# A change to a kernel

A Trainium2 kernel in Tile for eight cores. Each change is traced through the code before it is run; then its result is given, and at the end why.

## The inputs

From the reference program:

~~~python
kernel_name = 'mk_decoder_preln_d1_seqx_r4_60fcab'
~~~

The reference program's inputs, by name, type and shape, before any split over the cores:

~~~text
x: bfloat16 [2, 1024, 256]
ctx_768: bfloat16 [2, 77, 192]
L0_attn_Wq: bfloat16 [256, 256]
L0_attn_Wk: bfloat16 [256, 256]
L0_attn_Wv: bfloat16 [256, 256]
L0_attn_Wo: bfloat16 [256, 256]
L0_attn_last_k_init: bfloat16 [63, 16, 16]
L0_attn_last_v_init: bfloat16 [63, 16, 16]
L0_xattn_w_q: bfloat16 [256, 1024]
L0_xattn_w_k: bfloat16 [192, 1024]
L0_xattn_w_v: bfloat16 [192, 1024]
L0_xattn_w_out: bfloat16 [1024, 256]
L0_xattn_b_out: bfloat16 [256]
L0_ffn_shared_w1: bfloat16 [256, 1024]
L0_ffn_shared_b1: bfloat16 [1024]
L0_ffn_shared_w2: bfloat16 [1024, 256]
L0_ffn_shared_b2: bfloat16 [256]
L0_ffn_router_w: bfloat16 [256, 8]
L0_ffn_router_b: bfloat16 [8]
L0_ffn_exp_w1: bfloat16 [8, 256, 1024]
L0_ffn_exp_b1: bfloat16 [8, 1024]
L0_ffn_exp_w2: bfloat16 [8, 1024, 256]
L0_ffn_exp_b2: bfloat16 [8, 256]
~~~

## The kernel

This version passes the check below. Lines that stand in the diff are not repeated here, as marked.

~~~python
import concourse.bass as bass
import concourse.tile as tile
# ... lines 3 to 8 stand in the diff
PSUM = bass.MemoryType.PSUM
NEG = -1e30
def input_shard_spec():
    return {}
def kernel(tc, ins, outs):
    nc = tc.nc
    out = outs[0]
# ... lines 16 to 52 stand in the diff
            nc.sync.dma_start(out=t[:], in_=src.partition_broadcast(128))
            return t
        bo_bc = bcast_row("bo_bc", ins["L0_xattn_b_out"][:], 256)
        sb2_bc = bcast_row("sb2_bc", ins["L0_ffn_shared_b2"][:], 256)
# ... lines 57 to 67 stand in the diff
        nc.sync.dma_start(out=sw2[:], in_=ins["L0_ffn_shared_w2"][:, :].rearrange("(k p) f -> p k f", p=128))
        ew1, ew2 = [], []
        for e in range(8):
            a = cst.tile([128, 2, 1024], BF, name=f"ew1_{e}")
            b = cst.tile([128, 8, 256], BF, name=f"ew2_{e}")
            nc.sync.dma_start(out=a[:], in_=ins["L0_ffn_exp_w1"][e, :, :].rearrange("(k p) f -> p k f", p=128))
            nc.sync.dma_start(out=b[:], in_=ins["L0_ffn_exp_w2"][e, :, :].rearrange("(k p) f -> p k f", p=128))
            ew1.append(a)
            ew2.append(b)
        ones = cst.tile([128, 128], BF, name="ones")
        nc.gpsimd.memset(ones[:], 1.0)
# ... lines 79 to 94 stand in the diff
            nc.vector.tensor_copy(maskQ[:, i, :], pt[:, 0:128])
        mhalf = cst.tile([128, 1], F32, name="mhalf")
        nc.gpsimd.memset(mhalf[:], -0.5)
        fsel = cst.tile([128, 8], F32, name="fsel")
        nc.vector.memset(fsel[:], 0.0)
        nc.vector.memset(fsel[:, 0:1], 1.0)
        nc.vector.memset(fsel[:, 4:5], 1.0)
        pid_v = nc.vector.partition_id()
        flag = cst.tile([128, 1], F32, name="flag")
        nc.vector.tensor_copy(flag[:], fsel[:, bass.ds(pid_v, 1)])
        nflag = cst.tile([128, 1], F32, name="nflag")
        nc.vector.tensor_scalar(nflag[:], flag[:], -1.0, 1.0, op0=ALU.mult, op1=ALU.add)
        bsel = cst.tile([128, 8], F32, name="bsel")
        nc.vector.memset(bsel[:, 0:4], 0.0)
# ... lines 109 to 121 stand in the diff
                for o in range(2):
                    nc.tensor.transpose(pt[:, k * 256 + o * 128:k * 256 + o * 128 + 128],
                                        wqkvo[n][:, o, k * 128:(k + 1) * 128], ident[:])
            if n in ("Wq", "Wk"):
                for k in range(2):
                    src = pt[:, k * 256:(k + 1) * 256].rearrange("p (h d) -> p h d", d=16)
                    if n == "Wq":
                        nc.scalar.activation(wT[n][:, k, :, 0:16], src, ACT.Copy, scale=0.25)
                    else:
# ... lines 131 to 140 stand in the diff
            mv = rot.tile([128, 2], F32, tag="mv", name=f"mv_{name}")
            rs = rot.tile([128, 1], F32, tag="rs", name=f"rs_{name}")
            nc.vector.bn_stats(st[0:np_, :], src)
            nc.vector.bn_aggr(mv[0:np_, :], st[0:np_, :])
            nc.vector.tensor_scalar(rs[0:np_, :], mv[0:np_, 1:2], 1e-5, None, op0=ALU.add)
            nc.gpsimd.tensor_tensor(rs[0:np_, :], rs[0:np_, :], mhalf[0:np_, :], ALU.pow)
# ... lines 147 to 158 stand in the diff
            nc.tensor.transpose(ptv[:, k, 0:64], xnh[:, k * 128:(k + 1) * 128], ident[0:64, 0:64])
            for t in range(2):
# ... lines 161 to 178 stand in the diff
                    j = jj * 4 + j4
                    for k in range(2):
# ... lines 181 to 187 stand in the diff
                for k in range(2):
                    nc.tensor.matmul(pv[0:77, :], lhsT=ctxT[:, k, 0:77], rhs=wv2[:, k, jj * 512:(jj + 1) * 512],
                                     start=(k == 0), stop=(k == 1))
# ... lines 191 to 198 stand in the diff
                nc.tensor.matmul(pq[:, 0:256], lhsT=wT["Wq"][:, k, 4 * i:4 * i + 4, :].rearrange("p a b -> p (a b)"),
                                 rhs=xnT[:, k, 64:320], start=(k == 0), stop=(k == 1))
            nc.scalar.copy(QT[:, i, :], pq[:, 0:256])
            pk = bank(f"pk{i}")
            for k in range(2):
                nc.tensor.matmul(pk[:, 0:320], lhsT=wT["Wk"][:, k, 4 * i:4 * i + 4, :].rearrange("p a b -> p (a b)"),
                                 rhs=xnT[:, k, :], start=(k == 0), stop=(k == 1))
            nc.tensor.matmul(pk[:, 0:64], lhsT=kinit_p[0:63, 4 * i:4 * i + 4, :].rearrange("p a b -> p (a b)"),
                             rhs=shf[0:63, 0:64], start=False, stop=True, skip_group_check=True)
# ... lines 208 to 214 stand in the diff
                nc.tensor.matmul(pv[:, 0:256], lhsT=xnT[:, k, 64 * b:64 * b + 128], rhs=wT["Wv"][:, k, :],
                                 start=(k == 0), stop=(k == 1 and b > 0))
            if b == 0:
# ... lines 218 to 226 stand in the diff
            for r in range(4):
                bk = bank(f"s1_{t}{r}")
                nc.tensor.matmul(bk[:], lhsT=ident[:], rhs=maskQ[:].rearrange("p a b -> p (a b)"), start=True, stop=True,
                                 skip_group_check=True)
                s1.append(bk)
            for i in range(4):
                for u in range(2):
                    b = 2 * t + u
                    for r in range(4):
                        nc.tensor.matmul(s1[r][64 * u:64 * u + 64, 128 * i:128 * i + 128],
# ... lines 237 to 250 stand in the diff
                nc.tensor.matmul(bk[:], lhsT=ident[:], rhs=maskT[:].rearrange("p a b -> p (a b)"), start=True, stop=True,
                                 skip_group_check=True)
                for i in range(4):
                    nc.tensor.matmul(bk[:, 128 * i:128 * i + 128], lhsT=negm[:, r, i:i + 1].to_broadcast([128, 128]),
                                     rhs=ident[:], start=False, stop=True, skip_group_check=True)
                s2.append(bk)
            for i in range(4):
                for u in range(2):
                    b = 2 * t + u
                    for r in range(4):
                        nc.tensor.matmul(s2[r][:, 128 * i + 64 * u:128 * i + 64 * u + 64],
                                         lhsT=KT[32 * r:32 * r + 32, i, 64 * b:64 * b + 128],
                                         rhs=QT[32 * r:32 * r + 32, i, 64 * b:64 * b + 64],
                                         start=False, stop=True, skip_group_check=True)
            for r in range(4):
                nc.scalar.activation(PT[:, r].rearrange("p i u q -> p (i u q)"), s2[r][:], ACT.Exp)
            V["PT", t] = PT
        def a_out(t):
            PT = V["PT", t]
            po = bank(f"po{t}")
            pov = po[:, 0:272].rearrange("p (h d) -> p h d", d=17)
            for r in range(4):
                for i in range(4):
                    h = 4 * i + r
                    for u in range(2):
                        nc.tensor.matmul(pov[64 * u:64 * u + 64, h, :], lhsT=PT[:, r, i, u, :], rhs=VA[2 * t + u][:, h, :],
                                         start=True, stop=True, skip_group_check=True)
            V["pov", t] = pov
        def a_norm(t):
# ... lines 280 to 286 stand in the diff
            ao = V["ao", t]
            pt = bankh(f"pt_ao{t}")
# ... lines 289 to 295 stand in the diff
            aoT = V["aoT", t]
            py = bank(f"py{t}")
            nc.tensor.matmul(py[:, 0:256], lhsT=ident[:], rhs=xb[:, t, :], start=True, stop=False)
            for k in range(2):
                nc.tensor.matmul(py[:, 0:256], lhsT=aoT[:, k, :], rhs=wT["Wo"][:, k, :], start=False, stop=(k == 1))
# ... lines 301 to 315 stand in the diff
            xn_ = V["xn" + tag, t]
            pt = bankh(f"pt_xn{tag}{t}")
            for k in range(2):
# ... lines 319 to 325 stand in the diff
                    j = jj * 4 + j4
                    for k in range(2):
                        nc.tensor.matmul(pq[:, j4 * 128:(j4 + 1) * 128], lhsT=wq2[:, k, j * 128:(j + 1) * 128],
                                         rhs=xn2T[:, k, 128 * t:128 * t + 128], start=(k == 0), stop=(k == 1))
                dst = QT2[:, jj * 4:(jj + 1) * 4, :].rearrange("p a b -> p (a b)")
                if jj == 0:
                    nc.scalar.activation(dst, pq[:], ACT.Copy, scale=0.125)
                else:
                    nc.vector.tensor_scalar(dst, pq[:], 0.125, None, op0=ALU.mult)
# ... lines 335 to 341 stand in the diff
                    j = jj * 4 + j4
                    for r in range(2):
                        nc.tensor.matmul(s1[r][:, j4 * 128:j4 * 128 + 77], lhsT=QT2[64 * r:64 * r + 64, j, :],
                                         rhs=KT2[64 * r:64 * r + 64, j, 0:77], start=True, stop=True, skip_group_check=True)
                for r in range(2):
                    nc.vector.tensor_reduce(out=negm[:, r, jj * 4:jj * 4 + 4],
                                            in_=s1[r][:].rearrange("p (j k) -> p j k", j=4)[:, :, 0:77],
                                            axis=AX.X, op=ALU.max, negate=True)
# ... lines 350 to 356 stand in the diff
                    for j4 in range(4):
                        j = jj * 4 + j4
                        nc.tensor.matmul(s2[r][:, j4 * 128:(j4 + 1) * 128], lhsT=negm[:, r, j:j + 1].to_broadcast([128, 128]),
                                         rhs=ident[:], start=(j4 == 0), stop=True, skip_group_check=True)
                for j4 in range(4):
                    j = jj * 4 + j4
                    for r in range(2):
                        nc.tensor.matmul(s2[r][:, j4 * 128:(j4 + 1) * 128], lhsT=KT2[64 * r:64 * r + 64, j, :],
                                         rhs=QT2[64 * r:64 * r + 64, j, :], start=False, stop=True, skip_group_check=True)
                for r in range(2):
                    nc.scalar.activation(P2[:, r, jj * 4:jj * 4 + 4, :].rearrange("p a b -> p (a b)"), s2[r][0:77, :], ACT.Exp)
            V["P2", t] = P2
# ... lines 369 to 376 stand in the diff
            pov = po[:, 0:260].rearrange("p (h d) -> p h d", d=65)
            for hh in range(4):
                h = 4 * g + hh
                nc.tensor.matmul(pov[:, hh, :], lhsT=P2[:, h % 2, h // 2, :], rhs=VA2[:, h, :], start=True, stop=True,
                                 skip_group_check=True)
            nc.vector.reciprocal(rc2[:], pov[:, :, 64])
            nc.vector.tensor_tensor(ao2[:, 4 * g:4 * g + 4, :], pov[:, :, 0:64],
                                    rc2[:].unsqueeze(2).to_broadcast([128, 4, 64]), ALU.mult)
        def b_tr(t, g):
            ao2, ao2T = V["ao2", t], V["ao2T", t]
            ao2f = ao2[:].rearrange("p h d -> p (h d)")
            pt = bankh(f"pt_ao2{t}{g}")
            for j in range(4):
                nc.tensor.transpose(pt[:, j * 128:(j + 1) * 128], ao2f[:, (4 * g + j) * 128:(4 * g + j + 1) * 128], ident[:])
            nc.scalar.copy(ao2T[:, 4 * g:4 * g + 4, :].rearrange("p a b -> p (a b)"), pt[:, 0:512])
        def b_proj(t):
            ao2T = V["ao2T", t]
            hi, lo = V["hl", t]
            py = bank(f"py2_{t}")
            nc.tensor.matmul(py[:, 0:256], lhsT=ident[:], rhs=hi[:], start=True, stop=False)
            nc.tensor.matmul(py[:, 0:256], lhsT=ident[:], rhs=lo[:], start=False, stop=False)
            for j in range(8):
                nc.tensor.matmul(py[:, 0:256], lhsT=ao2T[:, j, :], rhs=wo2[:, j, :], start=False, stop=(j == 7))
            V["x3", t] = py
# ... lines 401 to 406 stand in the diff
                nc.tensor.matmul(pr[:, 0:8], lhsT=xn3T[:, k, 128 * t:128 * t + 128], rhs=rw[:, k, :], start=(k == 0), stop=(k == 1))
            lg = rot.tile([128, 8], F32, tag="lg", name=f"lg{t}")
# ... lines 409 to 427 stand in the diff
        a_probs(1)
        for f in (a_out, a_norm, a_tr, a_proj):
            f(0)
            f(1)
        for t in range(2):
            ln_a(t, V["x2", t][:, 0:256], "b")
        ln_b(0, xn2T, "b")
        b_q(0)
        a_keep(0)
        ln_b(1, xn2T, "b")
        b_scores(0)
        b_q(1)
        a_keep(1)
        b_probs(0)
        b_scores(1)
        b_out(0, 0)
        b_out(0, 1)
        b_tr(0, 0)
        b_probs(1)
        b_out(0, 2)
        b_out(0, 3)
        b_tr(0, 1)
        b_proj(0)
        ln_a(0, V["x3", 0][:, 0:256], "c")
        b_keep(0)
        b_out(1, 0)
        b_out(1, 1)
        b_tr(1, 0)
        ln_b(0, xn3T, "c")
        b_out(1, 2)
        b_out(1, 3)
        b_tr(1, 1)
        b_proj(1)
        router(0)
        ln_a(1, V["x3", 1][:, 0:256], "c")
# ... lines 463 to 509 stand in the diff
            cc.wait_inc(recv, 16, acquire=[every[:]])
# ... lines 511 to 513 stand in the diff
~~~

## The check

Each version is built for the chip and then run in the instruction-level simulator with its race detector on. The run must end, and the outputs must be finite and agree with the reference within bounds. A version can fail by a data race, a semaphore race, a deadlock, NaN or inf, wrong values, a read of memory that it has not written, or a refusal by the build. The simulator fills memory that was never written with NaN and refuses most reads of bytes that still belong to an earlier tile. Tile gives a tile its slot at its first write; tiles of one tag take their slots in the order in which the code first writes them, while other ready work may be reordered; a deadlock over slots is found when the kernel is built.

## Change 1, to the kernel above

~~~diff
--- before.py
+++ after.py
@@ -3,6 +3,10 @@
 from concourse import mybir
 F32 = mybir.dt.float32
 BF = mybir.dt.bfloat16
+FP16 = mybir.dt.float16
+I32 = mybir.dt.int32
+U32 = mybir.dt.uint32
+ET = mybir.EngineType
 ACT = mybir.ActivationFunctionType
 ALU = mybir.AluOpType
 AX = mybir.AxisListType
@@ -16,37 +20,40 @@
     x_d = ins["x"][:, :, :].flatten_outer_dims()
     with tc.tile_pool(name="cst", bufs=1) as cst, \
          tc.tile_pool(name="wk", bufs=1) as wk, \
-         tc.tile_pool(name="rot", bufs=3) as rot, \
-         tc.tile_pool(name="psum", bufs=8, space=PSUM) as psum:
+         tc.tile_pool(name="rot", bufs=3) as rot:
+        ab_cm = tc.tile_pool(name="ab", bufs=1)
+        ab = ab_cm.__enter__()
+        psum_cm = tc.tile_pool(name="psum", bufs=8, space=PSUM)
+        psum = psum_cm.__enter__()
         def bank(name="bk"):
             return psum.tile([128, 512], F32, tag="b", name=name)
         def bankh(name="bh"):
             return psum.tile([128, 1024], BF, tag="b", name=name)
-        wqkvo = {n: cst.tile([128, 2, 256], BF, name=f"ld{n}") for n in ("Wq", "Wk", "Wv", "Wo")}
+        wqkvo = {n: ab.tile([128, 2, 256], BF, name=f"ld{n}") for n in ("Wq", "Wk", "Wv", "Wo")}
         def load_w(eng, n):
             eng.dma_start(out=wqkvo[n][:], in_=ins[f"L0_attn_{n}"][:, :].rearrange("(t p) d -> p t d", p=128))
         load_w(nc.scalar, "Wq")
         load_w(nc.scalar, "Wk")
-        kinit = cst.tile([64, 256], BF, name="kinit")
-        vinit = cst.tile([64, 256], BF, name="vinit")
+        kinit = ab.tile([64, 256], BF, name="kinit")
+        vinit = ab.tile([64, 256], BF, name="vinit")
         pid = nc.sync.partition_id()
-        xb = cst.tile([128, 2, 256], BF, name="xb")
+        xb = ab.tile([128, 2, 256], BF, name="xb")
         nc.sync.dma_start(out=xb[:], in_=x_d[bass.ds(pid * 256, 256), :].rearrange("(t p) d -> p t d", p=128))
-        xh = cst.tile([64, 256], BF, name="xh")
+        xh = ab.tile([64, 256], BF, name="xh")
         nc.sync.dma_start(out=xh[:], in_=x_d[bass.ds(((pid + 7) % 8) * 256 + 192, 64), :])
         nc.sync.dma_start(out=kinit[0:63, :], in_=ins["L0_attn_last_k_init"][:, :, :].rearrange("w h d -> w (h d)"))
         load_w(nc.sync, "Wv")
         nc.sync.dma_start(out=vinit[0:63, :], in_=ins["L0_attn_last_v_init"][:, :, :].rearrange("w h d -> w (h d)"))
         load_w(nc.sync, "Wo")
-        ctx2 = cst.tile([77, 2, 192], BF, name="ctx2")
+        ctx2 = ab.tile([77, 2, 192], BF, name="ctx2")
         nc.sync.dma_start(out=ctx2[:], in_=ins["ctx_768"][:, :, :].rearrange("b s c -> s b c"))
-        wk2 = cst.tile([96, 2, 1024], BF, name="wk2")
-        wv2 = cst.tile([96, 2, 1024], BF, name="wv2")
+        wk2 = ab.tile([96, 2, 1024], BF, name="wk2")
+        wv2 = ab.tile([96, 2, 1024], BF, name="wv2")
         nc.sync.dma_start(out=wk2[:], in_=ins["L0_xattn_w_k"][:, :].rearrange("(k p) o -> p k o", p=96))
         nc.sync.dma_start(out=wv2[:], in_=ins["L0_xattn_w_v"][:, :].rearrange("(k p) o -> p k o", p=96))
-        wq2 = cst.tile([128, 2, 1024], BF, name="wq2")
+        wq2 = ab.tile([128, 2, 1024], BF, name="wq2")
         nc.sync.dma_start(out=wq2[:], in_=ins["L0_xattn_w_q"][:, :].rearrange("(k p) o -> p k o", p=128))
-        wo2 = cst.tile([128, 8, 256], BF, name="wo2")
+        wo2 = ab.tile([128, 8, 256], BF, name="wo2")
         nc.sync.dma_start(out=wo2[:], in_=ins["L0_xattn_w_out"][:, :].rearrange("(k p) o -> p k o", p=128))
         def bcast_row(name, src, n):
             t = cst.tile([128, n], BF, name=name)
@@ -57,11 +64,13 @@
         rb_bc = bcast_row("rb_bc", ins["L0_ffn_router_b"][:], 8)
         rw = cst.tile([128, 2, 8], BF, name="rw")
         nc.sync.dma_start(out=rw[:], in_=ins["L0_ffn_router_w"][:, :].rearrange("(k p) e -> p k e", p=128))
-        b1row = cst.tile([72, 128], BF, name="b1row")
-        nc.sync.dma_start(out=b1row[0:64, :], in_=ins["L0_ffn_exp_b1"][:, :].rearrange("e (t p) -> (e t) p", p=128))
-        nc.sync.dma_start(out=b1row[64:72, :], in_=ins["L0_ffn_shared_b1"][:].rearrange("(t p) -> t p", p=128))
-        b2e = cst.tile([8, 256], BF, name="b2e")
-        nc.sync.dma_start(out=b2e[:], in_=ins["L0_ffn_exp_b2"][:, :])
+        b1blk = cst.tile([128, 9, 128], BF, name="b1blk")
+        nc.gpsimd.memset(b1blk[:], 0.0)
+        b2e = cst.tile([128, 256], BF, name="b2e")
+        nc.gpsimd.memset(b2e[:], 0.0)
+        nc.sync.dma_start(out=b1blk[0:8, 0:8, :], in_=ins["L0_ffn_exp_b1"][:, :].rearrange("e (t p) -> t e p", p=128))
+        nc.sync.dma_start(out=b1blk[0:8, 8, :], in_=ins["L0_ffn_shared_b1"][:].rearrange("(t p) -> t p", p=128))
+        nc.sync.dma_start(out=b2e[0:8, :], in_=ins["L0_ffn_exp_b2"][:, :])
         sw1 = cst.tile([128, 2, 1024], BF, name="sw1")
         sw2 = cst.tile([128, 8, 256], BF, name="sw2")
         nc.sync.dma_start(out=sw1[:], in_=ins["L0_ffn_shared_w1"][:, :].rearrange("(k p) f -> p k f", p=128))
@@ -79,16 +88,16 @@
         ident = cst.tile([128, 128], BF, name="ident")
         nc.gpsimd.affine_select(out=ident[:], in_=ones[:], pattern=[[-1, 128]], compare_op=ALU.is_equal,
                                 fill=0.0, base=0, channel_multiplier=1)
-        shift = cst.tile([128, 128], BF, name="shift")
+        shift = ab.tile([128, 128], BF, name="shift")
         nc.gpsimd.affine_select(out=shift[:], in_=ones[:], pattern=[[-1, 128]], compare_op=ALU.is_equal,
                                 fill=0.0, base=1, channel_multiplier=1)
-        maskT = cst.tile([128, 8, 64], BF, name="maskT")
+        maskT = ab.tile([128, 8, 64], BF, name="maskT")
         nc.gpsimd.memset(maskT[:], 0.0)
         nc.gpsimd.affine_select(out=maskT[:], in_=maskT[:], pattern=[[0, 8], [-1, 64]], compare_op=ALU.is_ge,
                                 fill=NEG, base=-1, channel_multiplier=1)
         nc.gpsimd.affine_select(out=maskT[:], in_=maskT[:], pattern=[[0, 8], [1, 64]], compare_op=ALU.is_ge,
                                 fill=NEG, base=64, channel_multiplier=-1)
-        maskQ = cst.tile([128, 4, 128], BF, name="maskQ")
+        maskQ = ab.tile([128, 4, 128], BF, name="maskQ")
         pt = bankh("pt_mask")
         nc.tensor.transpose(pt[:, 0:128], maskT[:, 0:2, :].rearrange("p a b -> p (a b)"), ident[:])
         for i in range(4):
@@ -109,13 +118,29 @@
         nc.vector.memset(bsel[:, 4:8], 1.0)
         bfl = cst.tile([128, 1], F32, name="bfl")
         nc.vector.tensor_copy(bfl[:], bsel[:, bass.ds(pid_v, 1)])
+        lstrict = cst.tile([128, 128], BF, name="lstrict")
+        pat = cst.tile([128, 8, 256], BF, name="pat")
+        iota = cst.tile([128, 512], FP16, name="iota")
+        iota1 = cst.tile([128, 256], FP16, name="iota1")
+        iota8 = cst.tile([128, 8], F32, name="iota8")
+        ones8 = cst.tile([128, 8], F32, name="ones8")
+        def route_consts():
+            nc.gpsimd.affine_select(out=lstrict[:], in_=ones[:], pattern=[[1, 128]], compare_op=ALU.is_gt,
+                                    fill=0.0, base=0, channel_multiplier=-1)
+            nc.gpsimd.memset(pat[:], 1.0)
+            nc.gpsimd.affine_select(out=pat[:], in_=pat[:], pattern=[[-1, 8], [0, 256]], compare_op=ALU.is_equal,
+                                    fill=0.0, base=0, channel_multiplier=1)
+            nc.gpsimd.iota(iota1[:], pattern=[[1, 256]], base=1, channel_multiplier=0, allow_small_or_imprecise_dtypes=True)
+            nc.gpsimd.iota(iota[:], pattern=[[1, 512]], base=1, channel_multiplier=0, allow_small_or_imprecise_dtypes=True)
+            nc.gpsimd.iota(iota8[:], pattern=[[1, 8]], base=0, channel_multiplier=0, allow_small_or_imprecise_dtypes=True)
+            nc.gpsimd.memset(ones8[:], 1.0)
         wT = {}
         for n in ("Wq", "Wk"):
-            t = cst.tile([128, 2, 16, 32], BF, name=f"T{n}")
+            t = ab.tile([128, 2, 16, 32], BF, name=f"T{n}")
             nc.vector.memset(t[:], 0.0)
             wT[n] = t
         for n in ("Wv", "Wo"):
-            wT[n] = cst.tile([128, 2, 256], BF, name=f"T{n}")
+            wT[n] = ab.tile([128, 2, 256], BF, name=f"T{n}")
         for n in ("Wq", "Wk", "Wv", "Wo"):
             pt = bankh(f"pt_{n}")
             for k in range(2):
@@ -131,10 +156,10 @@
                         nc.vector.tensor_copy(wT[n][:, k, :, 0:16], src)
             else:
                 nc.scalar.copy(wT[n][:].rearrange("p a b -> p (a b)"), pt[:, 0:512])
-        kinit_p = cst.tile([64, 16, 32], BF, name="kinit_p")
+        kinit_p = ab.tile([64, 16, 32], BF, name="kinit_p")
         nc.gpsimd.memset(kinit_p[:], 0.0)
         nc.gpsimd.tensor_copy(kinit_p[0:63, :, 0:16], kinit[0:63, :].rearrange("p (h d) -> p h d", d=16))
-        shf = cst.tile([64, 128], BF, name="shf")
+        shf = ab.tile([64, 128], BF, name="shf")
         nc.vector.tensor_scalar(shf[:], shift[0:64, :], flag[0:64, :], None, op0=ALU.mult)
         def layernorm(src, dst, np_, name, extra=None):
             st = rot.tile([128, 6], F32, tag="st", name=f"st_{name}")
@@ -147,12 +172,12 @@
             if extra is not None:
                 nc.vector.tensor_mul(rs[0:np_, :], rs[0:np_, :], extra)
             nc.vector.tensor_scalar(dst, src, mv[0:np_, 0:1], rs[0:np_, :], op0=ALU.subtract, op1=ALU.mult)
-        xn = wk.tile([128, 2, 256], BF, name="xn")
-        xnh = wk.tile([64, 256], BF, name="xnh")
+        xn = ab.tile([128, 2, 256], BF, name="xn")
+        xnh = ab.tile([64, 256], BF, name="xnh")
         for t in range(2):
             layernorm(xb[:, t, :], xn[:, t, :], 128, f"a{t}")
         layernorm(xh[:], xnh[:], 64, "ah", extra=nflag[0:64, :])
-        xnT = wk.tile([128, 2, 320], BF, name="xnT")
+        xnT = ab.tile([128, 2, 320], BF, name="xnT")
         pt = bankh("pt_xn")
         ptv = pt[:, 0:640].rearrange("p (k n) -> p k n", k=2)
         for k in range(2):
@@ -161,18 +186,18 @@
                 nc.tensor.transpose(ptv[:, k, 64 + t * 128:192 + t * 128], xn[:, t, k * 128:(k + 1) * 128], ident[:])
         nc.vector.tensor_copy(xnT[:], ptv)
         def ctx_prep():
-            ctxs = wk.tile([77, 192], BF, name="ctxs")
+            ctxs = ab.tile([77, 192], BF, name="ctxs")
             nbfl = cst.tile([128, 1], F32, name="nbfl")
             nc.vector.tensor_scalar(nbfl[:], bfl[:], -1.0, 1.0, op0=ALU.mult, op1=ALU.add)
             nc.gpsimd.tensor_scalar(ctxs[:], ctx2[:, 0, :], nbfl[0:77, :], None, op0=ALU.mult)
             nc.vector.scalar_tensor_tensor(ctxs[:], ctx2[:, 1, :], bfl[0:77, :], ctxs[:], op0=ALU.mult, op1=ALU.add)
-            ctxT = wk.tile([96, 2, 128], BF, name="ctxT")
+            ctxT = ab.tile([96, 2, 128], BF, name="ctxT")
             nc.gpsimd.memset(ctxT[:], 0.0)
             pt = bankh("pt_ctx")
             for k in range(2):
                 nc.tensor.transpose(pt[0:96, k * 128:k * 128 + 77], ctxs[:, k * 96:(k + 1) * 96], ident[0:77, 0:77])
             nc.vector.tensor_copy(ctxT[:, :, 0:77], pt[0:96, 0:256].rearrange("p (k n) -> p k n", k=2)[:, :, 0:77])
-            KT2 = wk.tile([128, 8, 128], BF, name="KT2")
+            KT2 = ab.tile([128, 8, 128], BF, name="KT2")
             for jj in range(2):
                 pk = bank(f"pk2_{jj}")
                 for j4 in range(4):
@@ -181,7 +206,7 @@
                         nc.tensor.matmul(pk[:, j4 * 128:(j4 + 1) * 128], lhsT=wk2[:, k, j * 128:(j + 1) * 128], rhs=ctxT[:, k, :],
                                          start=(k == 0), stop=(k == 1))
                 nc.scalar.copy(KT2[:, jj * 4:(jj + 1) * 4, :].rearrange("p a b -> p (a b)"), pk[:])
-            VA2 = wk.tile([77, 16, 65], BF, name="VA2")
+            VA2 = ab.tile([77, 16, 65], BF, name="VA2")
             nc.gpsimd.memset(VA2[:, :, 64:65], 1.0)
             for jj in range(2):
                 pv = bank(f"pv2_{jj}")
@@ -191,8 +216,8 @@
                 nc.scalar.copy(VA2[:, jj * 8:(jj + 1) * 8, 0:64], pv[0:77, :].rearrange("p (h d) -> p h d", d=64))
             return KT2, VA2
         KT2, VA2 = ctx_prep()
-        QT = wk.tile([128, 4, 256], BF, name="QT")
-        KT = wk.tile([128, 4, 320], BF, name="KT")
+        QT = ab.tile([128, 4, 256], BF, name="QT")
+        KT = ab.tile([128, 4, 320], BF, name="KT")
         for i in range(4):
             pq = bank(f"pq{i}")
             for k in range(2):
@@ -208,7 +233,7 @@
             nc.vector.tensor_copy(KT[:, i, :], pk[:, 0:320])
         VA = []
         for b in range(4):
-            va = wk.tile([128, 16, 17], BF, name=f"va{b}")
+            va = ab.tile([128, 16, 17], BF, name=f"va{b}")
             nc.gpsimd.memset(va[:, :, 16:17], 1.0)
             pv = bank(f"pv{b}")
             for k in range(2):
@@ -218,9 +243,8 @@
                 nc.tensor.matmul(pv[:, 0:256], lhsT=shf[0:63, :], rhs=vinit[0:63, :], start=False, stop=True)
             nc.scalar.copy(va[:, :, 0:16], pv[:, 0:256].rearrange("p (h d) -> p h d", d=16))
             VA.append(va)
-        xn2T = wk.tile([128, 2, 256], BF, name="xn2T")
+        xn2T = ab.tile([128, 2, 256], BF, name="xn2T")
         xn3T = wk.tile([128, 2, 256], BF, name="xn3T")
-        comb = wk.tile([128, 2, 8], F32, name="comb")
         V = {}
         def a_scores(t):
             s1 = []
@@ -237,14 +261,14 @@
                                          lhsT=QT[32 * r:32 * r + 32, i, 64 * b:64 * b + 64],
                                          rhs=KT[32 * r:32 * r + 32, i, 64 * b:64 * b + 128],
                                          start=False, stop=True, skip_group_check=True)
-            negm = wk.tile([128, 4, 4], BF, name=f"negm{t}")
+            negm = ab.tile([128, 4, 4], BF, name=f"negm{t}")
             for r in range(4):
                 nc.vector.tensor_reduce(out=negm[:, r, :], in_=s1[r][:].rearrange("p (i k) -> p i k", i=4), axis=AX.X,
                                         op=ALU.max, negate=True)
             V["negm", t] = negm
         def a_probs(t):
             negm = V["negm", t]
-            PT = wk.tile([128, 4, 4, 2, 64], BF, name=f"PT{t}")
+            PT = ab.tile([128, 4, 4, 2, 64], BF, name=f"PT{t}")
             s2 = []
             for r in range(4):
                 bk = bank(f"s2_{t}{r}")
@@ -280,7 +304,7 @@
             pov = V["pov", t]
             rc = rot.tile([128, 16], F32, tag="rc", name=f"rc{t}")
             nc.vector.reciprocal(rc[:], pov[:, :, 16])
-            ao = wk.tile([128, 16, 16], BF, name=f"ao{t}")
+            ao = ab.tile([128, 16, 16], BF, name=f"ao{t}")
             nc.vector.tensor_tensor(ao[:], pov[:, :, 0:16], rc[:].unsqueeze(2).to_broadcast([128, 16, 16]), ALU.mult)
             V["ao", t] = ao
         def a_tr(t):
@@ -289,7 +313,7 @@
             aof = ao[:].rearrange("p h d -> p (h d)")
             for k in range(2):
                 nc.tensor.transpose(pt[:, k * 128:(k + 1) * 128], aof[:, k * 128:(k + 1) * 128], ident[:])
-            aoT = wk.tile([128, 2, 128], BF, name=f"aoT{t}")
+            aoT = ab.tile([128, 2, 128], BF, name=f"aoT{t}")
             nc.scalar.copy(aoT[:].rearrange("p a b -> p (a b)"), pt[:, 0:256])
             V["aoT", t] = aoT
         def a_proj(t):
@@ -301,15 +325,15 @@
             V["x2", t] = py
         def a_keep(t):
             py = V["x2", t]
-            x2b = wk.tile([128, 256], F32, name=f"x2b_{t}")
+            x2b = ab.tile([128, 256], F32, name=f"x2b_{t}")
             nc.vector.tensor_tensor(x2b[:], py[:, 0:256], bo_bc[:], ALU.add)
-            hi = wk.tile([128, 256], BF, name=f"x2hi_{t}")
+            hi = ab.tile([128, 256], BF, name=f"x2hi_{t}")
             nc.gpsimd.tensor_copy(hi[:], x2b[:])
-            lo = wk.tile([128, 256], BF, name=f"x2lo_{t}")
+            lo = ab.tile([128, 256], BF, name=f"x2lo_{t}")
             nc.gpsimd.tensor_tensor(lo[:], x2b[:], hi[:], ALU.subtract)
             V["hl", t] = (hi, lo)
         def ln_a(t, src, tag):
-            xn_ = wk.tile([128, 256], BF, name=f"xn{tag}_{t}")
+            xn_ = (wk if tag == "c" else ab).tile([128, 256], BF, name=f"xn{tag}_{t}")
             layernorm(src, xn_[:], 128, f"{tag}{t}")
             V["xn" + tag, t] = xn_
         def ln_b(t, dstT, tag):
@@ -319,7 +343,7 @@
                 nc.tensor.transpose(pt[:, k * 128:(k + 1) * 128], xn_[:, k * 128:(k + 1) * 128], ident[:])
             nc.scalar.copy(dstT[:, :, 128 * t:128 * t + 128], pt[:, 0:256].rearrange("p (k n) -> p k n", k=2))
         def b_q(t):
-            QT2 = wk.tile([128, 8, 128], BF, name=f"QT2_{t}")
+            QT2 = ab.tile([128, 8, 128], BF, name=f"QT2_{t}")
             for jj in range(2):
                 pq = bank(f"pq2_{t}{jj}")
                 for j4 in range(4):
@@ -335,7 +359,7 @@
             V["QT2", t] = QT2
         def b_scores(t):
             QT2 = V["QT2", t]
-            negm = wk.tile([128, 2, 8], BF, name=f"negmx{t}")
+            negm = ab.tile([128, 2, 8], BF, name=f"negmx{t}")
             for jj in range(2):
                 s1 = [bank(f"x1_{t}{jj}{r}") for r in range(2)]
                 for j4 in range(4):
@@ -350,7 +374,7 @@
             V["negmx", t] = negm
         def b_probs(t):
             QT2, negm = V["QT2", t], V["negmx", t]
-            P2 = wk.tile([77, 2, 8, 128], BF, name=f"P2_{t}")
+            P2 = ab.tile([77, 2, 8, 128], BF, name=f"P2_{t}")
             for jj in range(2):
                 s2 = [bank(f"x2_{t}{jj}{r}") for r in range(2)]
                 for r in range(2):
@@ -369,8 +393,8 @@
         def b_out(t, g):
             P2 = V["P2", t]
             if g == 0:
-                V["ao2", t] = wk.tile([128, 16, 64], BF, name=f"ao2_{t}")
-                V["ao2T", t] = wk.tile([128, 8, 128], BF, name=f"ao2T_{t}")
+                V["ao2", t] = ab.tile([128, 16, 64], BF, name=f"ao2_{t}")
+                V["ao2T", t] = ab.tile([128, 8, 128], BF, name=f"ao2T_{t}")
             ao2 = V["ao2", t]
             rc2 = rot.tile([128, 4], F32, tag="rc2", name=f"rc2_{t}{g}")
             po = bank(f"po2_{t}{g}")
@@ -401,6 +425,14 @@
         def b_keep(t):
             acc[t] = wk.tile([128, 256], F32, name=f"acc{t}")
             nc.vector.tensor_tensor(acc[t][:], V["x3", t][:, 0:256], sb2_bc[:], ALU.add)
+        M = wk.tile([128, 2, 8], BF, name="M")
+        O = wk.tile([128, 2, 2, 8], F32, name="O")
+        zer = wk.tile([128, 128], BF, name="zer")
+        nc.gpsimd.memset(zer[:], 0.0)
+        comb = wk.tile([128, 2, 128], BF, name="comb")
+        nc.gpsimd.memset(comb[:], 0.0)
+        wsel = wk.tile([128, 2, 2], F32, name="wsel")
+        diag = wk.tile([128, 2, 2, 128], BF, name="diag")
         def router(t):
             pr = bank(f"pr{t}")
             for k in range(2):
@@ -409,19 +441,35 @@
             nc.vector.tensor_tensor(lg[:], pr[:, 0:8], rb_bc[:], ALU.add)
             m8 = rot.tile([128, 8], F32, tag="m8", name=f"m8{t}")
             nc.vector.max(m8[:], lg[:])
+            ix = rot.tile([128, 8], U32, tag="ix", name=f"ix{t}")
+            nc.vector.max_index(ix[:], m8[:], lg[:])
+            ixf = rot.tile([128, 2], F32, tag="ixf", name=f"ixf{t}")
+            nc.vector.tensor_copy(ixf[:], ix[:, 0:2])
+            for a in range(2):
+                nc.vector.tensor_scalar(O[:, t, a, :], iota8[:], ixf[:, a:a + 1], None, op0=ALU.is_equal)
+            nc.vector.tensor_tensor(M[:, t, :], O[:, t, 0, :], O[:, t, 1, :], ALU.add)
             nm = rot.tile([128, 1], F32, tag="nm", name=f"nm{t}")
-            nc.vector.tensor_scalar(nm[:], m8[:, 0:1], -1.0, None, op0=ALU.mult)
+            nc.gpsimd.tensor_scalar(nm[:], m8[:, 0:1], -1.0, None, op0=ALU.mult)
             ex = rot.tile([128, 8], F32, tag="ex", name=f"ex{t}")
             zz = rot.tile([128, 1], F32, tag="zz", name=f"zz{t}")
+            e2 = rot.tile([128, 1], F32, tag="e2", name=f"e2{t}")
             nc.scalar.activation(ex[:], lg[:], ACT.Exp, bias=nm[:], accum_out=zz[:])
-            em = rot.tile([128, 8], F32, tag="em", name=f"em{t}")
-            ss = rot.tile([128, 1], F32, tag="ss", name=f"ss{t}")
-            nc.vector.scalar_tensor_tensor(em[:], lg[:], m8[:, 1:2], ex[:], op0=ALU.is_ge, op1=ALU.mult, accum_out=ss[:])
+            nc.scalar.activation(e2[:], m8[:, 1:2], ACT.Exp, bias=nm[:])
+            V["rt", t] = (zz, e2)
+        def router_w(t):
+            zz, e2 = V["rt", t]
             dn = rot.tile([128, 1], F32, tag="dn", name=f"dn{t}")
-            nc.vector.scalar_tensor_tensor(dn[:], zz[:], 1e-9, ss[:], op0=ALU.mult, op1=ALU.add)
-            nc.vector.reciprocal(dn[:], dn[:])
-            nc.vector.tensor_scalar(comb[:, t, :], em[:], dn[:], None, op0=ALU.mult)
+            nc.vector.tensor_scalar(dn[:], zz[:], 1e-9, e2[:], op0=ALU.mult, op1=ALU.add)
+            nc.vector.tensor_scalar(dn[:], dn[:], 1.0, None, op0=ALU.add)
+            nc.vector.reciprocal(wsel[:, t, 0:1], dn[:])
+            nc.vector.tensor_tensor(wsel[:, t, 1:2], wsel[:, t, 0:1], e2[:], ALU.mult)
+            ctmp = rot.tile([128, 8], F32, tag="ctmp", name=f"ctmp{t}")
+            nc.vector.tensor_scalar(ctmp[:], O[:, t, 0, :], wsel[:, t, 0:1], None, op0=ALU.mult)
+            nc.vector.scalar_tensor_tensor(comb[:, t, 0:8], O[:, t, 1, :], wsel[:, t, 1:2], ctmp[:], op0=ALU.mult, op1=ALU.add)
+            for a in range(2):
+                nc.vector.tensor_scalar(diag[:, t, a, :], ident[:], wsel[:, t, a:a + 1], None, op0=ALU.mult)
         acc = [None, None]
+        route_consts()
         a_scores(0)
         a_scores(1)
         a_probs(0)
@@ -463,47 +511,184 @@
         b_keep(1)
         ln_b(1, xn3T, "c")
         router(1)
-        pt = bankh("pt_b1")
-        nc.tensor.transpose(pt[:, 0:72], b1row[:], ident[0:72, 0:72])
-        b1T = cst.tile([128, 72], F32, name="b1T")
-        nc.vector.tensor_copy(b1T[:], pt[:, 0:72])
-        combb = wk.tile([128, 2, 8], BF, name="combb")
-        nc.vector.tensor_copy(combb[:], comb[:])
-        pt = bankh("pt_cb")
-        for t in range(2):
-            nc.tensor.transpose(pt[0:8, 128 * t:128 * t + 128], combb[:, t, :], ident[:])
-        cT = wk.tile([8, 256], BF, name="cT")
-        nc.vector.tensor_copy(cT[:], pt[0:8, 0:256])
-        mine = wk.tile([128, 512], BF, name="mine")
-        for e in range(9):
-            w1, w2 = (sw1, sw2) if e == 0 else (ew1[e - 1], ew2[e - 1])
-            bo = 64 if e == 0 else 8 * (e - 1)
-            hT = rot.tile([128, 8, 256], BF, tag="hT", name=f"hT{e}")
-            for f2 in range(4):
-                ph = bank(f"ph{e}_{f2}")
-                for ff in range(2):
-                    f = f2 * 2 + ff
-                    for k in range(2):
-                        nc.tensor.matmul(ph[:, ff * 256:(ff + 1) * 256], lhsT=w1[:, k, f * 128:(f + 1) * 128], rhs=xn3T[:, k, :],
-                                         start=(k == 0), stop=(k == 1))
-                    nc.scalar.activation(hT[:, f, :], ph[:, ff * 256:(ff + 1) * 256], ACT.Gelu, bias=b1T[:, bo + f:bo + f + 1])
-            py = bank(f"pe{e}")
+        psum_cm.__exit__(None, None, None)
+        ab_cm.__exit__(None, None, None)
+        fw_cm = tc.tile_pool(name="fw", bufs=1, reuse_waits="tile")
+        fw = fw_cm.__enter__()
+        ps_h_cm = tc.tile_pool(name="ps_h", bufs=2, space=PSUM, reuse_waits="tile")
+        ps_h = ps_h_cm.__enter__()
+        ps_y_cm = tc.tile_pool(name="ps_y", bufs=1, space=PSUM, reuse_waits="tile")
+        ps_y = ps_y_cm.__enter__()
+        ps_a_cm = tc.tile_pool(name="ps_a", bufs=1, space=PSUM, reuse_waits="tile")
+        ps_a = ps_a_cm.__enter__()
+        def h2(name):
+            return ps_h.tile([128, 4, 256], F32, tag="h", name=name)
+        pys = [ps_y.tile([128, 2, 256], F32, tag=f"y{i}", name=f"pys{i}") for i in range(2)]
+        pacc = ps_a.tile([128, 2, 256], F32, name="pacc")
+        misc = ps_a.tile([128, 512], F32, tag="misc", name="misc")
+        mine = fw.tile([128, 512], BF, name="mine")
+        yT = fw.tile([128, 2, 768], BF, name="yT")
+        PS = fw.tile([128, 2, 2, 512], BF, name="PS")
+        cntf = fw.tile([128, 8], F32, name="cntf")
+        basef = fw.tile([128, 16], F32, name="basef")
+        nc.gpsimd.memset(basef[:], 0.0)
+        regs = fw.tile([1, 16], I32, name="regs")
+        G = fw.tile([128, 4, 256], BF, name="G")
+        cT = fw.tile([128, 256], BF, name="cT")
+        with tc.manual_schedule(engines={ET.PE, ET.Activation}):
+            hS = fw.tile([128, 8, 256], BF, name="hS")
+            for hf in range(2):
+                ph = h2(f"phS{hf}")
+                for b in range(2):
+                    nc.tensor.matmul(ph[:, 2 * b:2 * b + 2, :], lhsT=b1blk[:, 8, :], rhs=pat[:, 4 * hf + 2 * b:4 * hf + 2 * b + 2, :],
+                                     start=True, stop=True, skip_group_check=True)
+                    for f in (2 * b, 2 * b + 1):
+                        for k in range(2):
+                            nc.tensor.matmul(ph[:, f, :], lhsT=sw1[:, k, (4 * hf + f) * 128:(4 * hf + f + 1) * 128],
+                                             rhs=xn3T[:, k, :], start=False, stop=True, skip_group_check=True)
+                nc.scalar.activation(hS[:, 4 * hf:4 * hf + 4, :].rearrange("p a b -> p (a b)"),
+                                     ph[:].rearrange("p a b -> p (a b)"), ACT.Gelu)
+            for i in range(2):
+                nc.tensor.matmul(pys[i][:], lhsT=zer[:], rhs=xn3T[:], start=True, stop=True)
+            nc.tensor.matmul(misc[:, 0:8], lhsT=lstrict[:], rhs=M[:, 0, :], start=True, stop=True, skip_group_check=True)
+            nc.tensor.matmul(misc[:, 8:16], lhsT=ones[:], rhs=M[:, 0, :], start=False, stop=True, skip_group_check=True)
+            nc.tensor.matmul(misc[:, 8:16], lhsT=lstrict[:], rhs=M[:, 1, :], start=False, stop=True, skip_group_check=True)
+            for t in range(2):
+                nc.tensor.matmul(misc[:, 16:24], lhsT=ones[:], rhs=M[:, t, :], start=False, stop=True, skip_group_check=True)
+            nc.vector.tensor_scalar(regs[:, 0:8], misc[0:1, 16:24], 1.0, None, op0=ALU.max)
+            q = fw.tile([128, 2, 8], F32, name="q")
+            PE_ = [fw.tile([128, 2, 256], BF, name=f"PE{e}") for e in range(8)]
+            for t in range(2):
+                nc.vector.scalar_tensor_tensor(q[:, t, :], misc[:, 8 * t:8 * t + 8], 1.0, M[:, t, :], op0=ALU.add, op1=ALU.mult)
+            for e in range(8):
+                for t in range(2):
+                    nc.vector.tensor_scalar(PE_[e][:, t, :], iota1[:], q[:, t, e:e + 1], None, op0=ALU.is_equal)
+            nc.vector.tensor_copy(cntf[:], misc[:, 16:24])
+            nc.vector.tensor_tensor_scan(basef[:, 1:9], ones8[:], cntf[:], 0.0, op0=ALU.mult, op1=ALU.add)
+            nc.vector.tensor_copy(regs[:, 8:16], basef[0:1, 0:8])
+            for t in range(2):
+                router_w(t)
+            ss = fw.tile([128, 2, 2], F32, name="ss")
+            sp = fw.tile([128, 2, 8], F32, name="sp")
+            for t in range(2):
+                nc.vector.tensor_tensor(sp[:, t, :], q[:, t, :], basef[:, 0:8], ALU.add)
+            for t in range(2):
+                for a in range(2):
+                    junk = rot.tile([128, 8], F32, tag="junk", name=f"junk{t}{a}")
+                    nc.vector.scalar_tensor_tensor(junk[:], O[:, t, a, :], 1.0, sp[:, t, :], op0=ALU.mult, op1=ALU.mult,
+                                                   accum_out=ss[:, t, a:a + 1])
+            for t in range(2):
+                for a in range(2):
+                    nc.vector.tensor_scalar(PS[:, t, a, :], iota[:], ss[:, t, a:a + 1], None, op0=ALU.is_equal)
             for t in range(2):
                 for f in range(8):
-                    last = f == 7 and e > 0
-                    nc.tensor.matmul(py[:, t * 256:(t + 1) * 256], lhsT=hT[:, f, 128 * t:128 * t + 128], rhs=w2[:, f, :],
-                                     start=(f == 0), stop=last)
-                if e == 0:
-                    nc.tensor.matmul(py[:, t * 256:(t + 1) * 256], lhsT=cT[:, 128 * t:128 * t + 128], rhs=b2e[:],
-                                     start=False, stop=True)
-            for t in range(2):
-                src = py[:, t * 256:(t + 1) * 256]
-                if e == 0:
-                    nc.vector.tensor_tensor(acc[t][:], src, acc[t][:], ALU.add)
+                    nc.tensor.matmul(pacc[:, t, :], lhsT=hS[:, f, 128 * t:128 * t + 128], rhs=sw2[:, f, :],
+                                     start=(t == 0 and f == 0), stop=True, skip_group_check=True)
+            kw = dict(skip_runtime_bounds_check_because="counts of 256 tokens that each pick two experts")
+            pe, ac, dv = nc.tensor, nc.scalar, nc.vector
+            val = {}
+            for eng, et in ((pe, ET.PE), (ac, ET.Activation)):
+                for h in range(2):
+                    _, vs = nc.values_load_multi_w_load_instructions(regs[0:1, 4 * h:4 * h + 4], engines=[et], min_val=1, max_val=256, **kw)
+                    for j in range(4):
+                        val[et, "n", 4 * h + j] = vs[j]
+            for h in range(2):
+                _, vs = nc.values_load_multi_w_load_instructions(regs[0:1, 8 + 4 * h:12 + 4 * h], engines=[ET.DVE], min_val=0, max_val=512, **kw)
+                for j in range(4):
+                    val[ET.DVE, "b", 4 * h + j] = vs[j]
+            for e in range(0, 8, 2):
+                n0, n1 = val[ET.PE, "n", e], val[ET.PE, "n", e + 1]
+                pe.move_shape([pe.shape_register(2 * e + j) for j in range(4)],
+                              [[(1, n0)], [(1, n0), (256, 2)], [(1, n1)], [(1, n1), (256, 2)]])
+                n0, n1 = val[ET.Activation, "n", e], val[ET.Activation, "n", e + 1]
+                ac.move_shape([ac.shape_register(2 * e + j) for j in range(4)],
+                              [[(1, n0), (256, 4)], [(1, n0), (256, 2)], [(1, n1), (256, 4)], [(1, n1), (256, 2)]])
+            hTs = {}
+            xg = {}
+            def gather(e):
+                r1 = pe.shape_register(2 * e)
+                pg = ps_a.tile([128, 2, 256], F32, tag="misc", name=f"pg{e}")
+                for d in range(2):
+                    for t in range(2):
+                        pe.matmul(pg[:, d, :].shape_from_register(r1), lhsT=V["xnc", t][:, d * 128:(d + 1) * 128],
+                                  rhs=PE_[e][:, t, :].shape_from_register(r1), start=(d == 0 and t == 0), stop=True,
+                                  skip_group_check=True)
+                xg[e] = rot.tile([128, 2, 256], BF, tag="xg", name=f"xg{e}")
+                rb = ac.shape_register(2 * e + 1)
+                ac.activation(xg[e][:].shape_from_register(rb), pg[:].shape_from_register(rb), ACT.Copy)
+            def mm1(e):
+                r1, r2 = pe.shape_register(2 * e), pe.shape_register(2 * e + 1)
+                ra = ac.shape_register(2 * e)
+                hT = rot.tile([128, 8, 256], BF, tag="hT", name=f"hT{e}")
+                hTs[e] = hT
+                for hf in range(2):
+                    ph = h2(f"ph{e}_{hf}")
+                    for b in range(2):
+                        f0 = 4 * hf + 2 * b
+                        pe.matmul(ph[:, 2 * b:2 * b + 2, :].shape_from_register(r2), lhsT=b1blk[:, e, :],
+                                  rhs=pat[:, f0:f0 + 2, :].shape_from_register(r2), start=True, stop=True, skip_group_check=True)
+                        for f in (2 * b, 2 * b + 1):
+                            for k in range(2):
+                                pe.matmul(ph[:, f, :].shape_from_register(r1),
+                                          lhsT=ew1[e][:, k, (4 * hf + f) * 128:(4 * hf + f + 1) * 128],
+                                          rhs=xg[e][:, k, :].shape_from_register(r1),
+                                          start=False, stop=True, skip_group_check=True)
+                    ac.activation(hT[:, 4 * hf:4 * hf + 4, :].shape_from_register(ra), ph[:].shape_from_register(ra), ACT.Gelu)
+            def mm2(e):
+                r1 = pe.shape_register(2 * e)
+                py = pys[e % 2]
+                for d in range(2):
+                    for f in range(8):
+                        pe.matmul(py[:, d, :].shape_from_register(r1), lhsT=ew2[e][:, f, d * 128:(d + 1) * 128],
+                                  rhs=hTs[e][:, f, :].shape_from_register(r1), start=(f == 0 and d == 0), stop=True,
+                                  skip_group_check=True)
+                dv.tensor_copy(yT[:, :, bass.ds(val[ET.DVE, "b", e], 256)], py[:])
+            gather(0)
+            gather(1)
+            mm1(0)
+            pG = h2("pG")
+            for st in range(4):
+                for t in range(2):
+                    for a in range(2):
+                        nc.tensor.matmul(pG[:, st, 128 * t:128 * t + 128], lhsT=PS[:, t, a, st * 128:(st + 1) * 128],
+                                         rhs=diag[:, t, a, :], start=(st % 2 == 0 and t == 0 and a == 0), stop=True,
+                                         skip_group_check=True)
+            nc.vector.tensor_copy(G[:].rearrange("p a b -> p (a b)"), pG[:].rearrange("p a b -> p (a b)"))
+            miscT = ps_h.tile([128, 2, 256], BF, tag="h", name="miscT")
+            for t in range(2):
+                nc.tensor.transpose(miscT[:, 0, 128 * t:128 * t + 128], comb[:, t, :], ident[:])
+            nc.vector.tensor_copy(cT[:], miscT[:, 0, :])
+            for e in range(1, 8):
+                if e < 7:
+                    gather(e + 1)
+                mm1(e)
+                mm2(e - 1)
+                if e == 1:
+                    for t in range(2):
+                        nc.tensor.matmul(pacc[:, t, :], lhsT=cT[:, 128 * t:128 * t + 128], rhs=b2e[:], start=False, stop=True,
+                                         skip_group_check=True)
+            mm2(7)
+            ysl = fw.tile([128, 4, 256], BF, name="ysl")
+            for g in range(2):
+                pt = ps_h.tile([128, 2, 256], BF, tag="h", name=f"ptr{g}")
+                for s_ in range(2):
+                    st = 2 * g + s_
+                    for d in range(2):
+                        nc.tensor.transpose(pt[:, s_, d * 128:(d + 1) * 128], yT[:, d, st * 128:(st + 1) * 128], ident[:])
+                if g == 0:
+                    nc.vector.tensor_copy(ysl[:, 0:2, :], pt[:])
                 else:
-                    dst = mine[:, t * 256:(t + 1) * 256] if e == 8 else acc[t][:]
-                    nc.vector.scalar_tensor_tensor(dst, src, comb[:, t, e - 1:e], acc[t][:], op0=ALU.mult, op1=ALU.add)
-        every = wk.tile([128, 8, 512], BF, name="every")
+                    nc.scalar.copy(ysl[:, 2:4, :], pt[:])
+            for st in range(4):
+                for t in range(2):
+                    nc.tensor.matmul(pacc[:, t, :], lhsT=G[:, st, 128 * t:128 * t + 128], rhs=ysl[:, st, :],
+                                     start=False, stop=True, skip_group_check=True)
+            for t in range(2):
+                nc.vector.tensor_tensor(mine[:, t * 256:(t + 1) * 256], pacc[:, t, :], acc[t][:], ALU.add)
+        ps_a_cm.__exit__(None, None, None)
+        ps_y_cm.__exit__(None, None, None)
+        ps_h_cm.__exit__(None, None, None)
+        every = fw.tile([128, 8, 512], BF, name="every")
         with tc.collective(replica_groups=[list(range(8))], shared_outs=[every[:]], sems=1) as cc:
             (recv,) = cc.sems
             cc.remote_dma_broadcast_einops(every[:], mine[:], remote_sem=recv, repeat="R p f -> S p R f")
@@ -511,3 +696,4 @@
         o = out[:, :, :].flatten_outer_dims()
         nc.sync.dma_start(out=o.rearrange("(r t p) d -> p (r t) d", r=8, p=128),
                           in_=every[:].rearrange("p r (t d) -> p (r t) d", d=256))
+        fw_cm.__exit__(None, None, None)
~~~

### Trace

1. Hunks in order.
- New dtypes and `ET`. `psum` and a new `ab` pool are entered by hand, and attention-only tiles move from `cst`/`wk` to `ab`.
- `b1row` and `b2e` become zero-padded `b1blk [128,9,128]` and `b2e [128,256]`.
- `route_consts` fills `lstrict`, `pat`, `iota`, `iota1`, `iota8`, `ones8`.
- `comb` becomes BF `[128,2,128]`. `M`, `O`, `zer`, `wsel`, `diag` are new.
- `router` uses `max_index`, and `router_w` makes the weights.
- The dense nine-expert loop is replaced by a shared part plus routed experts with runtime counts, in pools `fw`, `ps_h`, `ps_y`, `ps_a`. PE and ACT run under `manual_schedule`.
- `every` moves to `fw`.

2. Does anything outlive its pool? After `psum_cm.__exit__` and `ab_cm.__exit__` the new code reads `xn3T`, `acc`, `M`, `O`, `comb`, `wsel`, `diag` and `zer` (`wk`), constants in `cst`, statistics in `rot`, and `V["xnc", t]`. The last comes from `(wk if tag == "c" else ab)`, so it is in `wk`. The old `x3` banks were last read in `b_keep(1)` and `ln_a(1, ..., "c")`, before the exits. Nothing stale is read by name.

3. PSUM space. `ps_h`: `[128,4,256]` F32 is 4096 bytes, two banks, times `bufs=2` gives 4. `ps_y`: `y0`, `y1` give 2. `ps_a`: `pacc` and `misc` give 2. The sum is 8 of 8 banks, after `psum` has closed. SBUF: the experts take 64 KiB, and `ab` and `fw` hold their bytes in succession.

4. Biases. `b1blk[t, e, p]` is filled from "e (t p) -> t e p", after a memset to zero. `pat` keeps 1 where p - f == 0. Then `lhsT=b1blk[:, e, :]` with `pat[:, f0:f0+2, :]` gives b1[e, 128f+m] in each column. Partitions 8 to 127 are zero on both sides, so no unwritten bytes enter the K=128 sum. For hf=1, b=1, f0=6 and the slice is 6:8, the last one.

5. Accumulation bits in `ph`. Slices `2*b:2*b+2` are 2 KiB, exactly one bank, and each gets `start=True` on its bias matmul. The weight matmuls then add with `start=False` over the same n columns. `misc`: only `0:8` has start. Columns `8:16` and `16:24` find clear bits and overwrite, then add. `pacc` starts at t=0, f=0, and t=1, f=0 overwrites. `pG` has two st per bank, with start only on the even st at t=a=0. Each first write to other columns overwrites. The Trainium skill's PSUM page states just this: a matmul without the first flag overwrites where the bit is clear.

6. Ranks. `lstrict` keeps j - p > 0, so the product counts earlier tokens. Columns `8:16` add the tile-0 total to the tile-1 prefix. `q` = (rank+1)·M. `iota1` runs 1 to 256, so `PE_` is one-hot at column = rank, and an unselected token (q=0) matches nothing. FP16 holds integers to 512 exactly. The scan makes `basef[:,1:9]` inclusive counts, and column 0 is the memset zero, so `basef[:,0:8]` holds the starts. `sp` = base+rank+1 where selected, and the sum with `O` gives slot+1, compared with 1 to 512.

7. Do runtime shapes leave unwritten reads? `regs[:,0:8]` is max(count,1), so n is 1 to 256. `gather` writes n columns of `pg` and ACT reads n with stride 256. `xg`, `ph` and `hT` are written and read with the same n. ACT's `ra` covers four rows of stride 256, matching `[128,4,256]` on both sides. An empty expert has n=1 with an all-zero one-hot, which is finite.

8. The exception is `dv.tensor_copy(yT[..., bass.ds(base,256)], py[:])`, which reads all 256 columns. Are columns past n written? `pys[i]` gets `lhsT=zer[:]` over 512 columns first, with `zer` memset. Later flag clears leave data in place, so the extra columns are zeros or the values of an earlier expert. They are finite.

9. Junk columns in `yT`. Expert e writes base_e to base_e+255, and expert e+1 overwrites from base_e+n_e on. The copies overlap and sit on one engine in tile order. An expert with real count 0 writes junk at base_e, which the next covers. The last ends at base_7+n_7 = 512 with n_7 ≤ 256, so 0 to 511 are all written, and transposes read only `st*128` up to 511. The top write is 512+256 = 768, the tile's width. If expert 7 is empty, its junk starts at 512 and is not read.

10. Do the manual PE and ACT orders cycle with slots? `misc` is released by DVE reads needing only early matmuls, and then pg0 takes the slot. PE's `gather(1)` waits for ACT's copy of pg0, which is the next activation in ACT's written order after the two shared Gelus. Tag `h` goes phS0, phS1, ph0_0, ph0_1, pG, miscT, ph1_0. pG waits for the ph0_0 Gelu, and ph1_0 for the `G` copy, whose inputs `PS` and `diag` need DVE work on early results. In the middle trip e=4, pg5 waits for xg4, which ACT placed ahead of the e=3 Gelus. `xg` slot 0 is reused by xg3 after `mm1(0)` has been issued earlier on PE. `hT3` reuses slot 0 after `mm2(0)`. `mm2(2)` waits on the `yT` copy of expert 0. At the end ptr0 waits for the ph7_0 Gelu. Every wait points backwards.

11. Register bounds: base max 512 with `ds(...,256)` fits 768. `move_shape` fills indices 2e to 2e+3 for e=0,2,4,6, so 0 to 15, read as `2*e` and `2*e+1`. How many shape registers exist is not stated in the Trainium skill.

12. Router arithmetic. The old denominator was 1e-9·zz plus the sum of the two exps. With the maximum subtracted, the first is 1 and the second is `e2`, so dn = 1e-9·zz + e2 + 1, w0 = 1/dn, w1 = w0·e2. The tags `zz` and `e2` have two live tiles in three slots. `nm` on GpSimd reads SBUF `m8`, which is legal.

13. Output. `G[slot, token]` times `ysl[slot, d]` sums both picks, `cT` times the padded `b2e` adds expert biases, and `acc` carries x3 and the shared b2. All terms of the removed loop are present.

14. `every` now sits where `ab` tiles were, and peers write it. Could a peer write early? It is declared in `shared_outs=[every[:]]`, and a collective sends ready signals that peers wait for. Those follow this core's tile acquisition, and the `fw` pool waits on old tiles. The printed lines show no raw bypass.

15. No fault was found. The riskiest new access is the full-width `py[:]` copy. The `zer` matmul closes its unwritten columns, and the ascending overlapping copies close its junk. What remains is the builder's treatment of shape registers and pool reuse. The forecast is a pass.

Verdict before the run: it passes the check (chance of passing: 72 in 100).

### Result

The version passed the check.

## Why change 1 passed

A near version read memory that it had not written, or went out of bounds:

~~~text
concourse.bass_interp.WorkerFailure: Worker process crashed during simulation: 1 (exit code 1), 2 (exit code 1), 3 (exit code 1), 4 (exit code 1), 5 (exit code 1), 6 (exit code 1), 7 (exit code 1), 8 (exit code 1)
Worker 1 raised RuntimeError: Attempt to read data for psum tensor py0e_1478 (id: 99) accessed memory that's potentially conflicting with
- x2_111_946 (line 29, id: 70)
- po2_12_1038 (line 29, id: 79)
~~~

From that version to this one:

~~~diff
--- before.py
+++ after.py
@@ -428,4 +428,6 @@
         M = wk.tile([128, 2, 8], BF, name="M")
         O = wk.tile([128, 2, 2, 8], F32, name="O")
+        zer = wk.tile([128, 128], BF, name="zer")
+        nc.gpsimd.memset(zer[:], 0.0)
         comb = wk.tile([128, 2, 128], BF, name="comb")
         nc.gpsimd.memset(comb[:], 0.0)
@@ -516,5 +518,5 @@
         ps_h_cm = tc.tile_pool(name="ps_h", bufs=2, space=PSUM, reuse_waits="tile")
         ps_h = ps_h_cm.__enter__()
-        ps_y_cm = tc.tile_pool(name="ps_y", bufs=2, space=PSUM, reuse_waits="tile")
+        ps_y_cm = tc.tile_pool(name="ps_y", bufs=1, space=PSUM, reuse_waits="tile")
         ps_y = ps_y_cm.__enter__()
         ps_a_cm = tc.tile_pool(name="ps_a", bufs=1, space=PSUM, reuse_waits="tile")
@@ -522,4 +524,5 @@
         def h2(name):
             return ps_h.tile([128, 4, 256], F32, tag="h", name=name)
+        pys = [ps_y.tile([128, 2, 256], F32, tag=f"y{i}", name=f"pys{i}") for i in range(2)]
         pacc = ps_a.tile([128, 2, 256], F32, name="pacc")
         misc = ps_a.tile([128, 512], F32, tag="misc", name="misc")
@@ -546,4 +549,6 @@
                 nc.scalar.activation(hS[:, 4 * hf:4 * hf + 4, :].rearrange("p a b -> p (a b)"),
                                      ph[:].rearrange("p a b -> p (a b)"), ACT.Gelu)
+            for i in range(2):
+                nc.tensor.matmul(pys[i][:], lhsT=zer[:], rhs=xn3T[:], start=True, stop=True)
             nc.tensor.matmul(misc[:, 0:8], lhsT=lstrict[:], rhs=M[:, 0, :], start=True, stop=True, skip_group_check=True)
             nc.tensor.matmul(misc[:, 8:16], lhsT=ones[:], rhs=M[:, 0, :], start=False, stop=True, skip_group_check=True)
@@ -632,5 +637,5 @@
             def mm2(e):
                 r1 = pe.shape_register(2 * e)
-                py = ps_y.tile([128, 2, 256], F32, tag="y", name=f"py{e}e")
+                py = pys[e % 2]
                 for d in range(2):
                     for f in range(8):
@@ -650,5 +655,5 @@
                                          skip_group_check=True)
             nc.vector.tensor_copy(G[:].rearrange("p a b -> p (a b)"), pG[:].rearrange("p a b -> p (a b)"))
-            miscT = ps_y.tile([128, 2, 256], BF, tag="y", name="miscT")
+            miscT = ps_h.tile([128, 2, 256], BF, tag="h", name="miscT")
             for t in range(2):
                 nc.tensor.transpose(miscT[:, 0, 128 * t:128 * t + 128], comb[:, t, :], ident[:])
@@ -666,5 +671,5 @@
             ysl = fw.tile([128, 4, 256], BF, name="ysl")
             for g in range(2):
-                pt = ps_y.tile([128, 2, 256], BF, tag="y", name=f"ptr{g}")
+                pt = ps_h.tile([128, 2, 256], BF, tag="h", name=f"ptr{g}")
                 for s_ in range(2):
                     st = 2 * g + s_
~~~

The riskiest access is `dv.tensor_copy(yT[:, :, bass.ds(val[ET.DVE, "b", e], 256)], py[:])`. It reads all 256 columns of both `d` halves, while `mm2` writes only the n columns that `shape_from_register(r1)` names.

In the near version `py` was a fresh tile, `ps_y.tile(..., name=f"py{e}e")`. Columns past n had never been written under that name, and the bank still held earlier tiles. The message says so: a read of `py0e_1478` "potentially conflicting with" `x2_111_946` and `po2_12_1038`, two attention tiles of the closed `psum` pool.

Here `pys` holds two lasting tiles, and `nc.tensor.matmul(pys[i][:], lhsT=zer[:], rhs=xn3T[:], start=True, stop=True)` writes all 512 columns of each before any expert. `zer` is memset. `mm2` then reuses `pys[e % 2]`. Its `start=True` clears bits over the bank and leaves unwritten data, as the Trainium skill's PSUM page states, so the tail is zeros or an earlier expert's finite values.

That tail is discarded: each copy starts at its base, the next expert's copy overwrites it, and the transposes read columns 0 to 511 only. The rule, from the message, is that in most reads, such as this copy, the bytes read must have been written under the tile being read.

`miscT` and `ptr{g}` moved to tag `h`, keeping PSUM at 4 + 2 + 2 = 8 banks.

On a chip. No chip run of this version is shown, and a pass in the simulator leaves that open.

The trace in hindsight. Steps 8 and 9 decided it: the `zer` matmul fills the columns past n, and the ascending copies bury the tail. The near version's message confirms that this was the live risk. Step 10 follows the `misc` slot from one gather to the next through the ACT copy, and its order holds. Step 14 partly rested on unprinted tile and collective behaviour. The pass settles, for the simulator, step 11's open question on shape registers 0 to 15 and step 14's doubt over `every` on old `ab` bytes.

To carry over. When a matmul writes a runtime number of columns and a later copy reads the full width, check that something wrote the remaining columns of that same tile, and that their values are overwritten or never used.
